# Graph convolution, attention and mixture-of-experts block over eight batch pairs

A Trainium2 kernel in raw Bass, and a series of changes to it. Each change is traced through the code, then its result is given.

The kernel handles 16 batch entries as 8 pairs: each pair passes through the `front` steps (normalisation, graph convolution, attention, routing) and then through an FFN of 12 chunks, of which 8 are routed. `run` gives every compute engine the same order: the front of pair 0, a device loop that interleaves the front of pair p with the FFN of pair p - 1, and the FFN of pair 7. The sync engine loads `x_s` and stores `y_out`, while TensorE fills three ring banks of PSUM and the banks `num`, `g_ps`, `u_ps` and `d_ps`. Each `Signal` is a semaphore raised by 1 by every named instruction, and `at(pair, name)` is the count that stands for that instruction. Two opening memsets of `carrier` raise `ffn_dve.sem` by 1 and `out_stored` by 32, and the waits on those semaphores include these offsets.

## The inputs

The reference program's inputs, by name, type and shape:

~~~text
x: float32 [16, 256, 16, 16]
L0_conv_cheb: float32 [3, 256, 256]
L0_conv_Theta: float32 [3, 16, 16]
L0_conv_W1: float32 [16]
L0_conv_W2: float32 [16, 16]
L0_conv_W3: float32 [16]
L0_conv_b_s: float32 [1, 256, 256]
L0_conv_V_s: float32 [256, 256]
L0_conv_U1: float32 [256]
L0_conv_U2: float32 [16, 256]
L0_conv_U3: float32 [16]
L0_conv_b_e: float32 [1, 16, 16]
L0_conv_V_e: float32 [16, 16]
L0_conv_tw: float32 [16, 16, 1, 3]
L0_conv_tb: float32 [16]
L0_conv_rw: float32 [16, 16]
L0_conv_rb: float32 [16]
L0_conv_gamma: float32 [16]
L0_conv_beta: float32 [16]
L1_attn_Wq: float32 [256, 256]
L1_attn_Wk: float32 [256, 256]
L1_attn_Wv: float32 [256, 256]
L1_attn_Wo: float32 [256, 256]
L1_attn_bo: float32 [256]
L1_ffn_router_w: float32 [16, 256]
L1_ffn_correction_bias: float32 [16]
L1_ffn_gate_w: float32 [16, 256, 64]
L1_ffn_up_w: float32 [16, 256, 64]
L1_ffn_down_w: float32 [16, 64, 256]
L1_ffn_shared_gate_w: float32 [512, 256]
L1_ffn_shared_up_w: float32 [512, 256]
L1_ffn_shared_down_w: float32 [256, 512]
~~~

## The kernel

This version passes the check below. Parts that the changes do not touch are left out, as marked.

~~~python
import concourse.bass as bass
from concourse import mybir
from contextlib import ExitStack
F32 = mybir.dt.float32
F32R = mybir.dt.float32r
ALU = mybir.AluOpType
ACT = mybir.ActivationFunctionType
AX = mybir.AxisListType
P = 128
B = 16
N = 256
T = 16
L = 256
PAIRS = B // 2
HEADS = 16
EXPERTS = 16
HIDDEN = 64
SHARED = 512
FF = EXPERTS * HIDDEN + SHARED
CHUNKS = FF // P
ROUTED = EXPERTS * HIDDEN // P
BIG = 3e30
UNCHOSEN = -1e30
FILLER = -2e30
SMALL = {}
CONST = {}
def columns(table, parts):
    at = 0
    for name, width in parts:
        table[name] = (at, at + width)
        at += width
    return at
N_SMALL = columns(SMALL, [("u1", 256), ("u2", 256), ("u3", 1), ("w3", 1), ("w2", 16), ("w1", 1), ("ve", 16),
                          ("be", 16), ("tb", 16), ("rb", 16), ("gamma", 16), ("beta", 16), ("bo", 2),
                          ("router", 32), ("corr", 16)])
N_CONST = columns(CONST, [("ident", 128), ("mean8", 128), ("heads16", 128), ("causal", 128), ("even", 1), ("odd", 1),
                          ("halves", 32), ("head", 8), ("diag8", 8)])
class Signal:
    def __init__(self, sem, names, start=0):
        self.sem, self.names, self.start = sem, names, start
        self.turn = 0
    def at(self, pair, name):
        return pair * len(self.names) + self.names.index(name) + 1 + self.start
    def mark(self, name):
        assert self.names[self.turn % len(self.names)] == name, (name, self.names[self.turn % len(self.names)])
        self.turn += 1
        return self.sem, 1
FRONT = [("gn", 3), ("xT0", 1), ("xT1", 1), ("R", .5), ("y000", 0), ("M", .5), ("y001", 0), ("prod", 1), ("y010", 0),
         ("Epre", 2.5), ("y011", 0), ("Erep", 1.5), ("y100", 0), ("lr", 1.5), ("y101", 0), ("p2_0", 0), ("p2_1", 1),
         ("y110", 0), ("sp0", 0), ("y111", .5), ("sp1", 1.5), ("st0", 1), ("st1", 1), ("o0", 0), ("o1", 0.5), ("tc0", 0), ("tc1", 12),
         ("tok0", 1), ("tok1", 3), ("xl0", 0), ("xl1", 1), ("k0", 0), ("k1", 0), ("q0", 0), ("q1", 0), ("v0", 0), ("v1", 1),
         ("kt", 0.5), ("kv", 0), ("dent", 1), ("rd0", 0), ("rd1", 0), ("P0", 1), ("P1", 1.5), ("wo0", 0), ("wo1", 1),
         ("tk0", 1), ("tk1", 3), ("xn0", 0), ("xn1", 0), ("lg", 1.5), ("rt", 4), ("cb", 0)]
FRONT_NAMES = [name for name, _ in FRONT]
def ffn_steps():
    steps = []
    for j in range(CHUNKS):
        steps.append(("gu", j))
        if j < ROUTED:
            steps.append(("cm", j))
        if j:
            steps.append(("dn", j - 1))
    return steps + [("dn", CHUNKS - 1), ("out", 0)]
def schedule():
    ffn = ffn_steps()
    total = sum(w for _, w in FRONT)
    out, used, placed = [], 0.0, 0
    barrier = FRONT_NAMES.index("xn0")
    last_gu = ffn.index(("gu", CHUNKS - 1)) + 1
    for i, (name, weight) in enumerate(FRONT):
        if i == barrier:
# ... lines 72 to 75 left out
        used += weight
        while placed < min(len(ffn), round(used / total * len(ffn))):
            out.append(ffn[placed])
            placed += 1
    out += ffn[placed:]
    return out
SCORES = [f"s{b}{lc}{j}" for b in range(2) for lc in range(2) for j in range(4)]
TILES = [n for n in FRONT_NAMES[:FRONT_NAMES.index("P0")]] + SCORES + FRONT_NAMES[FRONT_NAMES.index("P1") + 1:]
RING = 3
SLOTS = -(-len(TILES) // RING) * RING
def graph_attention_moe(nc, x, out, small, consts, spread_rows, cheb, theta, tconv, vsT, bsT, wqkvT, woT, gateT, upT, down):
    x_v = x.rearrange("(p b) (c n) f t -> p b n c (f t)", b=2, n=P)
    out_v = out.rearrange("(p b) (c n) f t -> p b n c (f t)", b=2, n=P)
    with ExitStack() as ctx:
        def sb(name, shape, dt=F32):
            return ctx.enter_context(nc.sbuf_tensor(name, shape, dt))
        def sem(name):
            return ctx.enter_context(nc.semaphore(name))
        sm = sb("small_parameters", [P, N_SMALL])
        cs = sb("constants", [P, N_CONST])
        cheb_s = sb("cheb_s", [P, 3, 2, N])
        theta_s = sb("theta_s", [P, 4, 8, T])
        tconv_s = sb("tconv_s", [P, 10, T])
        vs_s = sb("vs_s", [P, 2, N])
        bs_s = sb("bs_s", [P, 2, N])
        u3blk = sb("u3blk", [P, 8])
        ve_h = sb("ve_h", [T, 4, T])
        carrier = sb("carrier", [1, 2])
        iw1 = sb("iw1", [T, 18])
        biasy = sb("biasy", [P, T])
        wqkv_h = sb("wqkv_h", [P, 2, 768], F32R)
        wqkv_l = sb("wqkv_l", [P, 2, 768], F32R)
        wo_s = sb("wo_s", [P, 2, N])
        router_h = sb("router_h", [P, 2, P], F32R)
        router_l = sb("router_l", [P, 2, P], F32R)
        gate_h = sb("gate_h", [P, 2, FF], F32R)
        gate_l = sb("gate_l", [P, 2, FF], F32R)
        up_h = sb("up_h", [P, 2, FF], F32R)
        up_l = sb("up_l", [P, 2, FF], F32R)
        down_h = sb("down_h", [P, CHUNKS, N], F32R)
# ... lines 116 to 122 left out
        def small_at(name, rows=P):
            a, b = SMALL[name]
            return sm[0:rows, a:b]
        def const_at(name, rows=P):
            a, b = CONST[name]
            return cs[0:rows, a:b]
        ident = const_at("ident")
        x_s = sb("x_s", [P, 2, 2, L])
# ... lines 131 to 147 left out
        def part(*shape):
            size = 1
            for s in shape:
                size *= s
            a = place[0]
            place[0] += size
            v = shared[:, a:a + size]
            names = "abcd"[:len(shape)]
            if len(shape) == 1:
                return v
            return v.rearrange(f"p ({' '.join(names)}) -> p {' '.join(names)}", **{n: s for n, s in zip(names, shape)})
        xg = part(2, 2, L)
        sT = part(2, 2, N)
# ... lines 161 to 228 left out
        bank = [ctx.enter_context(nc.psum_tensor(f"ring{i}", [P, 512], F32)) for i in range(RING)]
        num = ctx.enter_context(nc.psum_tensor("num", [P, 512], F32))
        g_ps = ctx.enter_context(nc.psum_tensor("g_ps", [P, 512], F32))
        u_ps = ctx.enter_context(nc.psum_tensor("u_ps", [P, 512], F32))
        d_ps = [ctx.enter_context(nc.psum_tensor(f"d_ps{m}", [P, 512], F32)) for m in range(2)]
        def tile(name):
            return bank[TILES.index(name) % RING]
        load = {n: sem("load_" + n) for n in ("small", "graph", "blocks")}
        x_loaded = sem("x_loaded")
        piece_loaded = [sem(f"piece_loaded{i}") for i in range(2)]
        piece_high = sem("piece_high")
        piece_low = sem("piece_low")
        out_stored = sem("out_stored")
        prep_dve = sem("prep_dve")
        prep_act = sem("prep_act")
        prep_pool = sem("prep_pool")
        prep_pe = sem("prep_pe")
        BI = ["0", "1"]
        filled = Signal(sem("bank_filled"), TILES)
        conv_dve = Signal(sem("conv_by_dve"), (
            [f"bn{q}" for q in range(4)] + [f"ag{q}" for q in range(4)] + ["msq", "m2", "gm", "gsq", "gvar"]
            + [f"xg{q}" for q in range(4)] + ["L00", "L01", "L10", "L11", "Lm", "R", "y000", "M", "y001", "te", "y010",
# ... lines 251 to 253 left out
            + ["sum0", "mean0", "sub0", "sum1", "mean1", "sub1", "vs0", "vv0", "vs1", "vv1", "n10", "n20", "n30", "n11", "n21", "n31"]))
        conv_act = Signal(sem("conv_by_act"), (
            ["xT0", "xT1", "y000", "y001", "thE", "y010", "expE", "y011", "y100", "l2", "r2", "y101", "th0", "th1", "y110", "ex00", "ex01", "y111",
             "ex10", "ex11", "sg0", "sg1", "relu0", "relu1", "sq0", "sq1"]))
        conv_pool = Signal(sem("conv_by_pool"), ["rstd", "xb", "vr0", "vr1"])
        norm_names = [f"bs{q}" for q in range(4)] + [f"ba{q}" for q in range(4)] + ["ve"] + [f"nm{q}" for q in range(4)] + ["lo0", "lo1"]
        attn_dve = Signal(sem("attn_by_dve"), norm_names + [
            "kmin0", "k0", "kmin1", "k1", "scan00", "scan01", "scan10", "scan11", "qmin0", "q0", "zq0", "qmin1", "q1", "zq1", "kvm", "da", "dr"]
            + [f"{n}" for n in SCORES[:8]] + ["at0"] + [f"{n}" for n in SCORES[8:]] + ["at1", "x20", "x21"])
        attn_act = Signal(sem("attn_by_act"), ["hi0", "hi1", "ek0", "ek1", "eq0", "eq1", "qe0", "qo0", "qe1", "qo1",
                                               "ve0", "vo0", "ve1", "vo1", "kt", "rdx", "rd0", "rd1"])
        attn_pool = Signal(sem("attn_by_pool"), ["rstd"])
        route_dve = Signal(sem("route_by_dve"), norm_names + [
            "one", "sig", "sb", "p1", "p2", "p3", "gs"] + [f"gx{q}" for q in range(4)] + ["gt"] + [f"gr{q}" for q in range(4)]
            + ["gn", "es"] + [f"ex{q}" for q in range(4)] + ["et"] + [f"er{q}" for q in range(4)]
            + ["ws", "wsum", "weps", "wrec", "wn", "wh", "wl"])
        route_act = Signal(sem("route_by_act"), ["hi0", "hi1", "lg", "eneg", "cb"])
        route_pool = Signal(sem("route_by_pool"), ["rstd"])
        pv_done = Signal(sem("pv_by_pe"), SCORES)
        ffn_pe = Signal(sem("ffn_by_pe"), [f"{k}{j}" for k, j in sum(([("g", j), ("u", j)] if k == "gu" else [(k, j)] for k, j in ffn_steps() if k != "out"), [])])
        fd = []
        fa = []
        for k, j in ffn_steps():
            if k == "gu":
                fd.append(f"h{j}")
                fa.append(f"si{j}")
            if k == "cm":
                fd.append(f"w{j}")
            if k == "cm" or k == "gu" and j >= ROUTED:
                fd.append(f"lo{j}")
                fa.append(f"hi{j}")
            if k == "out":
                fd += ["out0", "out1"]
        ffn_dve = Signal(sem("ffn_by_dve"), fd, start=1)
        ffn_act = Signal(sem("ffn_by_act"), fa)
        x2_kept = Signal(sem("x2_kept_by_pool"), ["x2k"])
        READ_OUT = {"gn": [(conv_dve, "gm")], "R": [(conv_dve, "R")], "M": [(conv_dve, "M")], "prod": [(conv_dve, "te")],
                    "Epre": [(conv_dve, "esub")], "Erep": [(conv_dve, "WE")], "lr": [(conv_act, "r2")],
                    "kt": [(attn_act, "kt")], "kv": [(attn_dve, "kvm")], "dent": [(attn_dve, "da")],
                    "lg": [(route_act, "lg")], "rt": [(route_act, "eneg")], "cb": [(route_act, "cb")]}
        for b in BI:
            READ_OUT["xT" + b] = [(conv_act, "xT" + b)]
            READ_OUT["p2_" + b] = [(conv_dve, "pb" + b)]
            READ_OUT["sp" + b] = [(conv_act, f"ex{b}1")]
            READ_OUT["st" + b] = [(conv_dve, f"A{b}2")]
            READ_OUT["o" + b] = [(conv_act, "sg" + b)]
# ... lines 300 to 314 left out
        def wait_bank(eng, p, name):
            slot = TILES.index(name)
            slot -= RING
            if slot < 0:
                if isinstance(p, int) and p == 0:
                    return
                slot += SLOTS
                if slot >= len(TILES):
                    slot -= RING
                p = p - 1
            for signal, result in READ_OUT[TILES[slot]]:
                eng.wait_ge(signal.sem, signal.at(p, result))
        def carry(dve):
            dve.memset(carrier[:, 0:1], 0.0)
        def mm3(eng, ps, wh, wl, xh, xl, start, stop):
            eng.matmul(ps, wh, xh, start=start, stop=False)
            eng.matmul(ps, wh, xl, start=False, stop=False)
            return eng.matmul(ps, wl, xh, start=False, stop=stop)
        def run(body):
            eng, front, ffn = body
            for name in FRONT_NAMES:
                front(0, name)
            with eng.Fori(1, PAIRS) as p:
                for kind, what in schedule():
                    if kind == "front":
                        front(p, what)
                    else:
                        ffn(p - 1, kind, what)
            for kind, what in ffn_steps():
                ffn(PAIRS - 1, kind, what)
        PIECES = [(wqkvT.rearrange("(c j) k -> j c k", j=P), wqkv_h[:, :, :], wqkv_l[:, :, :])]
        for w, high, low in ((gateT, gate_h, gate_l), (upT, up_h, up_l)):
# ... lines 347 to 351 left out
        SPLIT_AT = ["xT1", "Epre", "lr", "p2_1", "sp1", "st1", "tc1"]
        def piece(i):
            if i == len(PIECES) - 1:
                return scratch[0:32, 1536 * (i % 2):1536 * (i % 2) + 1024].rearrange("p (j m) -> p j m", m=P)
            v = scratch[:, 1536 * (i % 2):1536 * (i % 2) + 1536]
            c = {0: 2, 5: CHUNKS // 2, 6: CHUNKS // 2}.get(i)
            return v.rearrange("p (c n) -> p c n", c=c) if c else v
        block = ctx.enter_context(nc.Block())
        @block.sync
        def _(sp):
            for b in range(2):
                sp.dma_start(x_s[:, b], x_v[0, b]).then_inc(x_loaded, 16)
            sp.dma_start(cs[:, :], consts).then_inc(load["small"], 16)
            sp.dma_start(sm[:, :], small).then_inc(load["small"], 16)
            sp.wait_ge(prep_pool, 2)
            for t in range(8):
                rows = slice(16 * t, 16 * t + 16)
                sp.dma_start(theta_s[rows, :, t, :], theta).then_inc(load["blocks"], 16)
                sp.dma_start(tconv_s[rows, t:t + 3, :], tconv).then_inc(load["blocks"], 16)
            sp.dma_start(vs_s[:, :, :], vsT.rearrange("(c j) k -> j c k", j=P)).then_inc(load["graph"], 16)
            sp.dma_start(bs_s[:, :, :], bsT.rearrange("(c j) k -> j c k", j=P)).then_inc(load["graph"], 16)
            for k in range(3):
                sp.dma_start(cheb_s[:, k], cheb[k].rearrange("(c m) n -> m c n", m=P)).then_inc(load["graph"], 16)
            sp.dma_start(wo_s[:, :, :], woT.rearrange("(c j) k -> j c k", j=P)).then_inc(load["graph"], 16)
            for i, (src, _, _) in enumerate(PIECES):
                if i >= 2:
                    sp.wait_ge(piece_low, i - 1)
                sp.dma_start(piece(i), src).then_inc(piece_loaded[i % 2], 16)
            def prefetch(p, next_pair):
                sp.wait_ge(conv_dve.sem, conv_dve.at(p, "n31"))
                for b in range(2):
                    sp.dma_start(x_s[:, b], x_v[next_pair, b]).then_inc(x_loaded, 16)
            def store(p):
                sp.wait_ge(ffn_dve.sem, ffn_dve.at(p, "out1"))
                for b in range(2):
                    sp.dma_start(out_v[p, b], y_out[:, :, b * L:(b + 1) * L]).then_inc(out_stored, 16)
            prefetch(0, 1)
            with sp.Fori(1, PAIRS - 1) as p:
                prefetch(p, p + 1)
                store(p - 1)
            store(PAIRS - 2)
            store(PAIRS - 1)
            sp.wait_ge(out_stored, 32 * PAIRS + 32)
        @block.gpsimd
        def _(pool):
            pool.memset(theta_s[:, :, :, :], 0.0).then_inc(prep_pool, 1)
            pool.memset(tconv_s[:, :, :], 0.0).then_inc(prep_pool, 1)
            pool.memset(minus_half[:, :], -0.5).then_inc(prep_pool, 1)
            pool.memset(one[:, :], 1.0).then_inc(prep_pool, 1)
            pool.memset(ab[:, :, :], 0.0).then_inc(prep_pool, 1)
            pool.memset(v_s[:, :, :, :, :], 0.0).then_inc(prep_pool, 1)
            pool.memset(gs[:, :, :], FILLER).then_inc(prep_pool, 1)
            pool.memset(gtake[:, :, :], FILLER).then_inc(prep_pool, 1)
            pool.memset(es[:, :, :], FILLER).then_inc(prep_pool, 1)
            pool.memset(etake[:, :, :], FILLER).then_inc(prep_pool, 1)
            pool.wait_ge(prep_pool, 4)
            pool.wait_ge(load["small"], 32)
            def front(p, name):
                if name == "gn":
                    pool.wait_ge(conv_dve.sem, conv_dve.at(p, "gvar"))
                    pool.tensor_tensor(grstd[:, :], gvar[:, :], minus_half[:, 0:4], ALU.pow).then_inc(*conv_pool.mark("rstd"))
                if name == "xT0":
                    pool.wait_ge(conv_dve.sem, conv_dve.at(p, "xg3"))
                    beta = small_at("beta").unsqueeze(1).to_broadcast([P, 64, T])
                    v = x_s[:, :, :, :].rearrange("p b c (f t) -> p (b c f) t", t=T)
                    pool.tensor_tensor(v, v, beta, ALU.add).then_inc(*conv_pool.mark("xb"))
                if name in ("tc0", "tc1"):
                    b = int(name[2])
                    pool.wait_ge(conv_dve.sem, conv_dve.at(p, f"vv{b}"))
                    pool.tensor_tensor(vrstd[:, b], vsum[:, b], minus_half[:, :], ALU.pow).then_inc(*conv_pool.mark(f"vr{b}"))
                if name == "tok1":
                    pool.wait_ge(attn_dve.sem, attn_dve.at(p, "ve"))
                    pool.tensor_tensor(trs[:, :], tve[:, :], minus_half[:, 0:4], ALU.pow).then_inc(*attn_pool.mark("rstd"))
                if name == "tk1":
                    pool.wait_ge(route_dve.sem, route_dve.at(p, "ve"))
                    pool.tensor_tensor(trs[:, :], tve[:, :], minus_half[:, 0:4], ALU.pow).then_inc(*route_pool.mark("rstd"))
            def ffn(p, kind, j):
                if (kind, j) == ("gu", 0):
                    pool.wait_ge(attn_dve.sem, attn_dve.at(p, "x21"))
                    pool.wait_ge(ffn_dve.sem, ffn_dve.at(p, "h0") - 1)
                    pool.tensor_tensor(x2k[:, :, :], x2[:, :, :], one[:, 0:1].unsqueeze(1).to_broadcast([P, 2, 512]), ALU.mult).then_inc(*x2_kept.mark("x2k"))
            run((pool, front, ffn))
        @block.scalar
        def _(act):
            act.wait_ge(load["small"], 32)
            act.wait_ge(prep_dve, 1)
            act.activation(router_h[:, :, 0:16], small_at("router").rearrange("p (c e) -> p c e", c=2), ACT.Copy).then_inc(prep_act, 1)
            def split(i):
                act.wait_ge(piece_loaded[i % 2], 16 * (i // 2 + 1))
                act.activation(PIECES[i][1], piece(i), ACT.Copy).then_inc(piece_high, 1)
            split(0)
            def heads(ps, c):
                return ps.rearrange("p (lc j e) -> p (lc j) e", lc=2, e=32)[:, :, 16 * c:16 * c + 16]
            def front(p, name):
                t = tile(name) if name in TILES else None
                if name in TILES:
                    act_reads = name[:2] in ("xT", "y0", "y1", "lr", "sp", "xl", "xn", "rd", "lg", "rt", "cb", "kt") or name in (
                        "Epre", "o0", "o1", "q0", "q1", "k0", "k1", "v0", "v1")
                    if act_reads and name != "Epre" and name[:2] != "sp":
                        act.wait_ge(filled.sem, filled.at(p, name))
                if name in ("xT0", "xT1"):
# ... lines 453 to 521 left out
                if isinstance(p, int) and name in SPLIT_AT:
                    split(SPLIT_AT.index(name) + 1)
            def ffn(p, kind, j):
                if kind == "gu":
                    act.wait_ge(ffn_pe.sem, ffn_pe.at(p, f"g{j}"))
                    act.activation(sl, g_ps[:, :], ACT.Silu).then_inc(*ffn_act.mark(f"si{j}"))
                if kind == "cm" or kind == "gu" and j >= ROUTED:
                    act.wait_ge(ffn_dve.sem, ffn_dve.at(p, f"w{j}" if j < ROUTED else f"h{j}"))
                    act.activation(hh[:, j % 2, :], hb, ACT.Copy).then_inc(*ffn_act.mark(f"hi{j}"))
            run((act, front, ffn))
        @block.vector
        def _(dve):
            dve.memset(carrier[:, 0:1], 0.0).then_inc(ffn_dve.sem, 1)
            dve.memset(carrier[:, 1:2], 0.0).then_inc(out_stored, 32)
            dve.memset(router_h[:, :, :].bitcast(F32), 0.0).then_inc(prep_dve, 1)
            dve.memset(router_l[:, :, :].bitcast(F32), 0.0).then_inc(prep_dve, 1)
            dve.wait_ge(load["small"], 32)
            dve.tensor_scalar(u3blk[:, :], const_at("diag8"), small_at("u3"), None, ALU.mult).then_inc(prep_dve, 1)
            dve.tensor_scalar(ve_h[:, :, :], small_at("ve", T).unsqueeze(1).to_broadcast([T, 4, T]), 0.5, None, ALU.mult).then_inc(prep_dve, 1)
            dve.tensor_copy(iw1[:, 0:16], const_at("ident", T)[:, 0:16]).then_inc(prep_dve, 1)
            dve.tensor_copy(iw1[:, 16:17], small_at("w1", T)).then_inc(prep_dve, 1)
            dve.tensor_copy(iw1[:, 17:18], small_at("w1", T)).then_inc(prep_dve, 1)
            dve.tensor_tensor(biasy[:, :], small_at("tb"), small_at("rb"), ALU.add).then_inc(prep_dve, 1)
            dve.wait_ge(load["graph"], 96)
            dve.tensor_scalar(vs_s[:, :, :], vs_s[:, :, :], 0.5, None, ALU.mult).then_inc(prep_dve, 1)
            dve.wait_ge(prep_act, 1)
# ... lines 548 to 552 left out
            def split(i):
                _, high, low = PIECES[i]
                if low is not None:
                    dve.wait_ge(piece_high, i + 1)
                    dve.tensor_tensor(low, piece(i), high.bitcast(F32), ALU.subtract).then_inc(piece_low, 1)
            split(0)
            def layer_stats(p, sig, t, b):
                for lc in range(2):
                    q = 2 * b + lc
                    dve.bn_stats(tst[:, q, :], t[:, lc * N:(lc + 1) * N]).then_inc(*sig.mark(f"bs{q}"))
            def layer_norm(p, sig, pool_sig, tiles):
                dve.wait_ge(sig.sem, sig.at(p, "bs3"))
                carry(dve)
                for q in range(4):
                    dve.bn_aggr(tmv[:, q, :], tst[:, q, :]).then_inc(*sig.mark(f"ba{q}"))
                dve.wait_ge(sig.sem, sig.at(p, "ba3"))
                dve.tensor_scalar(tve[:, :], tmv[:, :, 1], 1e-5, None, ALU.add).then_inc(*sig.mark("ve"))
                dve.wait_ge(pool_sig.sem, pool_sig.at(p, "rstd"))
                for q in range(4):
                    dve.tensor_scalar(xt[:, q // 2, q % 2, :], tile(tiles[q // 2])[:, (q % 2) * N:(q % 2 + 1) * N],
                                      tmv[:, q, 0:1], trs[:, q:q + 1], ALU.subtract, ALU.mult).then_inc(*sig.mark(f"nm{q}"))
            def own(sig, p, name):
                dve.wait_ge(sig.sem, sig.at(p, name))
            def front(p, name):
# ... lines 577 to 580 left out
                if name == "gn":
# ... lines 582 to 584 left out
                    own(cv, p, "bn3")
                    carry(dve)
                    for q in range(4):
                        dve.bn_aggr(mv[:, q, :], stats[:, q, :]).then_inc(*cv.mark(f"ag{q}"))
# ... lines 589 to 660 left out
                if name == "tc1":
                    def by_time(v):
                        return v.rearrange("p m (t o) -> p m o t", o=T)
                    def per_row(v):
                        return v.rearrange("p (m o) -> p m o", m=2).unsqueeze(2).to_broadcast([P, 2, T, T])
                    for b in range(2):
                        dve.wait_ge(conv_act.sem, conv_act.at(p, f"relu{b}"))
# ... lines 668 to 721 left out
                if name in ("P0", "P1"):
                    b = int(name[1])
                    for n in SCORES[8 * b:8 * b + 8]:
                        i = SCORES.index(n)
                        if i >= 3:
                            dve.wait_ge(pv_done.sem, pv_done.at(p, SCORES[i - 3]))
# ... lines 728 to 750 left out
                if isinstance(p, int) and name in SPLIT_AT:
                    split(SPLIT_AT.index(name) + 1)
            def route(p):
                rt = route_dve
# ... lines 755 to 762 left out
                dve.tensor_tensor(pairs[:, :, 0:3], g[:, :, 0:3], g[:, :, 1:4], ALU.add).then_inc(*rt.mark("p1"))
                dve.tensor_tensor(pairs[:, :, 3:5], g[:, :, 0:2], g[:, :, 2:4], ALU.add).then_inc(*rt.mark("p2"))
                dve.tensor_tensor(pairs[:, :, 5:6], g[:, :, 0:1], g[:, :, 3:4], ALU.add).then_inc(*rt.mark("p3"))
                own(rt, p, "p3")
                dve.tensor_reduce(gs[:, :, 0:4], pairs[:, :, :].rearrange("p (q g) s -> p q g s", q=4), AX.X, ALU.max).then_inc(*rt.mark("gs"))
                own(rt, p, "gs")
                carry(dve)
                for q in range(4):
                    dve.max(gtop[:, q, :], gs[:, q, :]).then_inc(*rt.mark(f"gx{q}"))
                own(rt, p, "gx3")
                dve.tensor_copy(gtake[:, :, 0:2], gtop[:, :, 0:2]).then_inc(*rt.mark("gt"))
                own(rt, p, "gt")
                carry(dve)
                for q in range(4):
                    dve.match_replace(gmark[:, q, :], gtake[:, q, :], gs[:, q, :], BIG).then_inc(*rt.mark(f"gr{q}"))
                own(rt, p, "gr3")
                dve.tensor_scalar(gneg[:, :, :], gmark[:, :, 0:4], BIG / 2, UNCHOSEN, ALU.is_lt, ALU.mult).then_inc(*rt.mark("gn"))
                own(rt, p, "gn")
                dve.tensor_tensor(es[:, :, 0:16].rearrange("p q (g e) -> p q g e", e=4), scb[:, :, :].rearrange("p q (g e) -> p q g e", e=4),
                                  gneg[:, :, :].unsqueeze(3).to_broadcast([P, 4, 4, 4]), ALU.add).then_inc(*rt.mark("es"))
                own(rt, p, "es")
                carry(dve)
                for q in range(4):
                    dve.max(etop[:, q, :], es[:, q, 0:16]).then_inc(*rt.mark(f"ex{q}"))
                own(rt, p, "ex3")
                dve.tensor_copy(etake[:, :, 0:4], etop[:, :, 0:4]).then_inc(*rt.mark("et"))
                own(rt, p, "et")
                carry(dve)
                for q in range(4):
                    dve.match_replace(emark[:, q, :], etake[:, q, :], es[:, q, :], BIG).then_inc(*rt.mark(f"er{q}"))
                own(rt, p, "er3")
                dve.scalar_tensor_tensor(wsel[:, :, :], emark[:, :, 0:16], BIG / 2, sc[:, :, :], ALU.is_ge, ALU.mult).then_inc(*rt.mark("ws"))
                own(rt, p, "ws")
                dve.tensor_reduce(wsum[:, :], wsel[:, :, :], AX.X, ALU.add).then_inc(*rt.mark("wsum"))
                own(rt, p, "wsum")
                dve.tensor_scalar(wsum[:, :], wsum[:, :], 1e-20, None, ALU.add).then_inc(*rt.mark("weps"))
                own(rt, p, "weps")
                dve.reciprocal(wsum[:, :], wsum[:, :]).then_inc(*rt.mark("wrec"))
                own(rt, p, "wrec")
                dve.tensor_tensor(wsel[:, :, :], wsel[:, :, :], wsum[:, :].unsqueeze(2).to_broadcast([P, 4, EXPERTS]), ALU.mult).then_inc(*rt.mark("wn"))
                own(rt, p, "wn")
                dve.tensor_copy(whl[:, :, 0, :], wsel[:, :, :]).then_inc(*rt.mark("wh"))
                own(rt, p, "wh")
                dve.tensor_tensor(whl[:, :, 1, :], wsel[:, :, :], whl[:, :, 0, :].bitcast(F32), ALU.subtract).then_inc(*rt.mark("wl"))
            def ffn(p, kind, j):
                if kind == "gu":
                    dve.wait_ge(ffn_pe.sem, ffn_pe.at(p, f"u{j}"))
                    dve.wait_ge(ffn_act.sem, ffn_act.at(p, f"si{j}"))
                    dve.wait_ge(ffn_dve.sem, ffn_dve.at(p, f"h{j}") - 1)
                    dve.tensor_tensor(hb, sl, u_ps[:, :], ALU.mult).then_inc(*ffn_dve.mark(f"h{j}"))
                if kind == "cm":
                    dve.wait_ge(ffn_pe.sem, ffn_pe.at(p, f"cm{j}"))
                    dve.wait_ge(ffn_dve.sem, ffn_dve.at(p, f"h{j}"))
                    dve.tensor_tensor(hb, hb, g_ps[:, :], ALU.mult).then_inc(*ffn_dve.mark(f"w{j}"))
                if kind == "cm" or kind == "gu" and j >= ROUTED:
                    dve.wait_ge(ffn_act.sem, ffn_act.at(p, f"hi{j}"))
                    dve.tensor_tensor(hl[:, j % 2, :], hb, hh[:, j % 2, :].bitcast(F32), ALU.subtract).then_inc(*ffn_dve.mark(f"lo{j}"))
                if kind == "out":
                    dve.wait_ge(ffn_pe.sem, ffn_pe.at(p, f"dn{CHUNKS - 1}"))
                    dve.wait_ge(x2_kept.sem, x2_kept.at(p, "x2k"))
                    dve.wait_ge(out_stored, 32 * p + 32)
                    for m in range(2):
                        dve.tensor_tensor(y_out[:, m, :], d_ps[m][:, :], x2k[:, m, :], ALU.add).then_inc(*ffn_dve.mark(f"out{m}"))
            run((dve, front, ffn))
        @block.tensor
        def _(pe):
            pe.wait_ge(load["small"], 32)
            pe.wait_ge(load["blocks"], 256)
            pe.wait_ge(prep_dve, 10)
            pe.wait_ge(prep_pool, 10)
            f32 = filled
            def split_products(t, cols, rhs_h, rhs_l, wh, wl):
                for k in range(2):
                    last = mm3(pe, t, wh[:, k, cols], wl[:, k, cols], rhs_h[:, k, :], rhs_l[:, k, :], k == 0, k == 1)
                return last
            def scores(p, n):
                b, lc, j = map(int, n[1:])
                wait_bank(pe, p, n)
                rows, cols = slice(32 * j, 32 * j + 32), slice(b * L + lc * P, b * L + lc * P + P)
                for c in range(2):
                    for odd in range(2):
                        last = pe.matmul(tile(n)[:, (2 * c + odd) * P:(2 * c + odd + 1) * P], k_f[rows, c, cols],
                                         (q_o if odd else q_e)[rows, c, cols], start=True, stop=True, tile_position=(32 * j, 0))
                last.then_inc(*filled.mark(n))
            def weigh(p, n):
                b, lc, j = map(int, n[1:])
                pe.wait_ge(attn_dve.sem, attn_dve.at(p, n))
                rows = slice(32 * j, 32 * j + 32)
                i = SCORES.index(n)
                for c in range(2):
                    for odd in range(2):
                        last = pe.matmul(num[rows, c * L + lc * P:c * L + lc * P + P], v_s[:, b, lc, 4 * c + j, 16 * odd:16 * odd + 32],
                                         p_s[:, i % 3, (2 * c + odd) * P:(2 * c + odd + 1) * P], start=(lc == 0 and c == 0 and odd == 0),
                                         stop=(odd == 1), skip_group_check=True, tile_position=(0, 32 * j))
                last.then_inc(*pv_done.mark(n))
# ... lines 858 to 1039 left out
            def ffn(p, kind, j):
                if kind == "gu":
                    cols = slice(j * P, (j + 1) * P)
                    if j == 0:
                        pe.wait_ge(route_act.sem, route_act.at(p, "cb"))
                        if not isinstance(p, int):
                            pe.wait_ge(piece_low, len(PIECES) - 1)
                            pe.wait_ge(piece_high, len(PIECES))
                    if j:
                        pe.wait_ge(ffn_dve.sem, ffn_dve.at(p, f"w{j - 1}" if j - 1 < ROUTED else f"h{j - 1}"))
                    split_products(g_ps[:, :], cols, xf_h, xf_l, gate_h, gate_l).then_inc(*ffn_pe.mark(f"g{j}"))
                    split_products(u_ps[:, :], cols, xf_h, xf_l, up_h, up_l).then_inc(*ffn_pe.mark(f"u{j}"))
                if kind == "cm":
                    pe.wait_ge(ffn_act.sem, ffn_act.at(p, f"si{j}"))
                    pe.matmul(g_ps[:, :], spread[:, j, :], comb[:, :], start=True, stop=True).then_inc(*ffn_pe.mark(f"cm{j}"))
                if kind == "dn":
                    pe.wait_ge(ffn_dve.sem, ffn_dve.at(p, f"lo{j}"))
                    for m in range(2):
                        last = mm3(pe, d_ps[m][:, :], down_h[:, j, m * P:(m + 1) * P], down_l[:, j, m * P:(m + 1) * P],
                                   hh[:, j % 2, :], hl[:, j % 2, :], j == 0, j == CHUNKS - 1)
                    last.then_inc(*ffn_pe.mark(f"dn{j}"))
            run((pe, front, ffn))
def kernel(**inputs):
# ... lines 1063 to 1068 left out
    def rows(v):
        return _np.broadcast_to(v, (P, v.shape[-1]))
    def by_tf(v):
        return _np.concatenate([v] * 8, axis=0)
    def short(v):
        full = _np.zeros((P, v.shape[1]), f32)
        full[:v.shape[0]] = v
        return full
    u2 = a["L0_conv_U2"].T.reshape(2, P, 1, T)
    u2 = _np.broadcast_to(u2, (2, P, 8, T)).transpose(1, 0, 2, 3).reshape(P, 256)
# ... lines 1079 to 1106 left out
    for name, v in given.items():
        v = _np.ascontiguousarray(v)
        arrays[f"in_{name}"] = v
        args[name] = nc.dram_tensor(f"in_{name}", v.shape, _mybir.dt.from_np(v.dtype), kind="ExternalInput").ap()
    args["out"] = nc.dram_tensor("out_x", a["x"].shape, F32, kind="ExternalOutput").ap()
# ... lines 1112 to 1115 left out
~~~

## The check

Each version is built for the chip and then run in the instruction-level simulator with its race detector on. The run must end, and the outputs must be finite and agree with the reference within bounds. A version can fail by a data race (a PSUM bank conflict among them), a semaphore race, a deadlock, NaN or inf, wrong values, a read of memory that it has not written, or a refusal by the build. The simulator fills memory that was never written with NaN and refuses most reads of bytes that still belong to an earlier tile.

## Change 1, to the kernel above

~~~diff
--- before.py
+++ after.py
@@ -820,7 +820,7 @@
                 if kind == "out":
                     dve.wait_ge(ffn_pe.sem, ffn_pe.at(p, f"dn{CHUNKS - 1}"))
                     dve.wait_ge(x2_kept.sem, x2_kept.at(p, "x2k"))
-                    dve.wait_ge(out_stored, 32 * p + 32)
+                    dve.wait_ge(out_stored, 32 * p)
                     for m in range(2):
                         dve.tensor_tensor(y_out[:, m, :], d_ps[m][:, :], x2k[:, m, :], ALU.add).then_inc(*ffn_dve.mark(f"out{m}"))
             run((dve, front, ffn))
~~~

The vector engine's wait on `out_stored` before the two `y_out` additions drops from `32 * p + 32` to `32 * p`, while the opening memset of `carrier[:, 1:2]` still adds 32. Two things are to be checked: whether the new count is reached only after both stores of the previous pair have read `y_out`, and whether pair 0's additions need no store to have finished.

`store(p)` issues two DMAs that read `y_out`, each with `.then_inc(out_stored, 16)`, so every pair adds 32. The memset of `carrier[:, 1:2]` adds another 32 at the start. With both DMAs of `store(p - 1)` landed the semaphore stands at 32 + 32p. The changed line asks for `32 * p`, which is the count after `store(p - 2)`.

For pair 1 the wait is for 32, and the memset alone has supplied that. `store(0)` starts once `ffn_dve.at(0, "out1")` is reached, and its two DMAs then read `y_out`. When the vector engine comes to pair 1's `out` step, its wait passes without either DMA having finished, and `dve.tensor_tensor(y_out[:, m, :], ...)` overwrites the bytes they read. Only a count of 64 would stand for both.

Pair 0 is in order: its wait is for 0, and the first store begins only behind pair 0's own `out1`. From pair 1 on, the write of `y_out` is unordered against the store's reads, which is a data race.

Verdict: it fails with a data race.

Result: the version failed with a data race.

~~~text
RaceCondition: Single-core race (core 0)
WRITE(scratch) without proper synchronization with prior op READ(scratch) that updates out_stored to 48, but this WRITE only waited on out_stored >= 0. The prior op is SDMA packets on HWDGE queue of SP (qSPDynamicHW) engines 0,1,2,3,4,5,6,7,8,9,10,11,12,13,14,15 (#38 on engine 0).
Prior Instruction I-129 :  SP DMACopy out=[dt.float32@out_x_set:R[SP_tmp_127][[256, 128], [32768, 2], [1, 256]], R64[SP_bcreg1_lo:SP_bcreg1_hi]] in=[dt.float32@scratch_set+1024:[[3072, 128], [512, 2], [1, 256]], R64[SP_bcreg1_lo:SP_bcreg1_hi]] queue=qSPDynamicHW mode=Copy oob_is_err=True cce_op=AluOpType.bypass single_packet=False ant_dge_precooked=True  update:S[out_stored]+=16
[cut]
~~~

## Change 2, to the kernel above

~~~diff
--- before.py
+++ after.py
@@ -100,7 +100,7 @@
         bs_s = sb("bs_s", [P, 2, N])
         u3blk = sb("u3blk", [P, 8])
         ve_h = sb("ve_h", [T, 4, T])
-        carrier = sb("carrier", [1, 2])
+        carrier = sb("carrier", [1, 1])
         iw1 = sb("iw1", [T, 18])
         biasy = sb("biasy", [P, T])
         wqkv_h = sb("wqkv_h", [P, 2, 768], F32R)
@@ -284,7 +284,7 @@
                 fa.append(f"hi{j}")
             if k == "out":
                 fd += ["out0", "out1"]
-        ffn_dve = Signal(sem("ffn_by_dve"), fd, start=1)
+        ffn_dve = Signal(sem("ffn_by_dve"), fd)
         ffn_act = Signal(sem("ffn_by_act"), fa)
         x2_kept = Signal(sem("x2_kept_by_pool"), ["x2k"])
         READ_OUT = {"gn": [(conv_dve, "gm")], "R": [(conv_dve, "R")], "M": [(conv_dve, "M")], "prod": [(conv_dve, "te")],
@@ -325,7 +325,7 @@
             for signal, result in READ_OUT[TILES[slot]]:
                 eng.wait_ge(signal.sem, signal.at(p, result))
         def carry(dve):
-            dve.memset(carrier[:, 0:1], 0.0)
+            dve.memset(carrier[:, :], 0.0)
         def mm3(eng, ps, wh, wl, xh, xl, start, stop):
             eng.matmul(ps, wh, xh, start=start, stop=False)
             eng.matmul(ps, wh, xl, start=False, stop=False)
@@ -391,7 +391,7 @@
                 store(p - 1)
             store(PAIRS - 2)
             store(PAIRS - 1)
-            sp.wait_ge(out_stored, 32 * PAIRS + 32)
+            sp.wait_ge(out_stored, 32 * PAIRS)
         @block.gpsimd
         def _(pool):
             pool.memset(theta_s[:, :, :, :], 0.0).then_inc(prep_pool, 1)
@@ -531,8 +531,6 @@
             run((act, front, ffn))
         @block.vector
         def _(dve):
-            dve.memset(carrier[:, 0:1], 0.0).then_inc(ffn_dve.sem, 1)
-            dve.memset(carrier[:, 1:2], 0.0).then_inc(out_stored, 32)
             dve.memset(router_h[:, :, :].bitcast(F32), 0.0).then_inc(prep_dve, 1)
             dve.memset(router_l[:, :, :].bitcast(F32), 0.0).then_inc(prep_dve, 1)
             dve.wait_ge(load["small"], 32)
@@ -820,7 +818,7 @@
                 if kind == "out":
                     dve.wait_ge(ffn_pe.sem, ffn_pe.at(p, f"dn{CHUNKS - 1}"))
                     dve.wait_ge(x2_kept.sem, x2_kept.at(p, "x2k"))
-                    dve.wait_ge(out_stored, 32 * p + 32)
+                    dve.wait_ge(out_stored, 32 * p)
                     for m in range(2):
                         dve.tensor_tensor(y_out[:, m, :], d_ps[m][:, :], x2k[:, m, :], ALU.add).then_inc(*ffn_dve.mark(f"out{m}"))
             run((dve, front, ffn))
~~~

The two opening `carrier` memsets that raise `ffn_dve.sem` and `out_stored` go, the offsets of 1 and 32 leave the counts, and `carrier` becomes one column. Two things are to be checked: whether every wait on `out_stored` still stands for the same finished stores of `y_out`, and whether every wait through `ffn_dve.at`, including those with `- 1`, still stands for the same vector instruction.

`out_stored` is now raised only by the two DMAs of each `store`, 16 apiece. After `store(p - 1)` the full count is 32p, the value in `dve.wait_ge(out_stored, 32 * p)`. `store(p)` begins only after `ffn_dve.at(p, "out1")`, so no later store can fill that count early. Pair 0 waits for 0 and has no store before it. The sync engine's last wait, `32 * PAIRS`, is 256, the sum of all 8 stores.

`fd` holds 34 names: 12 `h`, 8 `w`, 12 `lo` and 2 `out`. Each marked instruction adds 1. The memset's 1 and `start=1` leave together, so `at(p, name)` equals the number of increments up to and including that instruction.

`ffn_dve.at(p, "h0") - 1` is 34p: the increment of `out1` of pair p - 1 completes it, and for pair 0 it is 0, so neither Pool nor the vector engine blocks. `ffn_dve.at(p, "h1") - 1` is 34p + 3, which is `lo0`. In `carry`, `carrier[:, :]` is the one column allocated.

Verdict: it passes the check.

Result: the version passed the check.

## Change 3, to the kernel above

~~~diff
--- before.py
+++ after.py
@@ -391,7 +391,7 @@
                 store(p - 1)
             store(PAIRS - 2)
             store(PAIRS - 1)
-            sp.wait_ge(out_stored, 32 * PAIRS + 32)
+            sp.wait_ge(out_stored, 32 * PAIRS)
         @block.gpsimd
         def _(pool):
             pool.memset(theta_s[:, :, :, :], 0.0).then_inc(prep_pool, 1)
~~~

The sync engine's last wait on `out_stored` drops from `32 * PAIRS + 32` to `32 * PAIRS`, and the vector engine's opening increment of 32 stays. Two things are to be checked: whether the kernel cannot end before both DMAs of `store(PAIRS - 1)` have landed in `out`, and whether the vector engine's own waits on `out_stored` still match the increments they count.

The memset of `carrier[:, 1:2]` adds 32 to `out_stored`, and each of the 8 stores adds 2 × 16. The total is 32 + 256 = 288. The new last wait, `32 * PAIRS`, is 256, which is the memset plus seven stores.

`store(PAIRS - 1)` waits for `ffn_dve.at(p, "out1")` of pair 7 before it issues its two DMAs. Ahead of those additions the vector engine passes `dve.wait_ge(out_stored, 32 * p + 32)`, which for p = 7 is 256. The semaphore therefore already stands at 256 when the last two DMAs are issued. The sync engine's closing wait passes at once, and its program ends there with both transfers into `out` still open.

The vector engine's own waits still match: `32 * p + 32` is the memset's 32 plus the 32p of stores 0 to p - 1. Its highest value is that same 256, so it does not cover the last store either. The program can end with the final two increments of `out_stored` unawaited, a semaphore race, and the last pair's output not known to have landed.

Verdict: it fails with a semaphore race.

Result: the version failed with a semaphore race.

~~~text
SemaphoreRace: The program ends on core 0 but no engine of the core is ordered after these semaphore increments. Wait for each on core 0 before the program ends (a plain Pool drain also waits for Pool's own DMAs):
  semaphore $108 out_stored: SP (I-141) (incremented it to 272), SP (I-142) (incremented it to 288)
~~~

## Change 4, on top of change 2

~~~diff
--- before.py
+++ after.py
@@ -36,11 +36,11 @@
 N_CONST = columns(CONST, [("ident", 128), ("mean8", 128), ("heads16", 128), ("causal", 128), ("even", 1), ("odd", 1),
                           ("halves", 32), ("head", 8), ("diag8", 8)])
 class Signal:
-    def __init__(self, sem, names, start=0):
-        self.sem, self.names, self.start = sem, names, start
+    def __init__(self, sem, names):
+        self.sem, self.names = sem, names
         self.turn = 0
     def at(self, pair, name):
-        return pair * len(self.names) + self.names.index(name) + 1 + self.start
+        return pair * len(self.names) + self.names.index(name) + 1
     def mark(self, name):
         assert self.names[self.turn % len(self.names)] == name, (name, self.names[self.turn % len(self.names)])
         self.turn += 1
@@ -770,7 +770,6 @@
                 own(rt, p, "gx3")
                 dve.tensor_copy(gtake[:, :, 0:2], gtop[:, :, 0:2]).then_inc(*rt.mark("gt"))
                 own(rt, p, "gt")
-                carry(dve)
                 for q in range(4):
                     dve.match_replace(gmark[:, q, :], gtake[:, q, :], gs[:, q, :], BIG).then_inc(*rt.mark(f"gr{q}"))
                 own(rt, p, "gr3")
@@ -779,13 +778,11 @@
                 dve.tensor_tensor(es[:, :, 0:16].rearrange("p q (g e) -> p q g e", e=4), scb[:, :, :].rearrange("p q (g e) -> p q g e", e=4),
                                   gneg[:, :, :].unsqueeze(3).to_broadcast([P, 4, 4, 4]), ALU.add).then_inc(*rt.mark("es"))
                 own(rt, p, "es")
-                carry(dve)
                 for q in range(4):
                     dve.max(etop[:, q, :], es[:, q, 0:16]).then_inc(*rt.mark(f"ex{q}"))
                 own(rt, p, "ex3")
                 dve.tensor_copy(etake[:, :, 0:4], etop[:, :, 0:4]).then_inc(*rt.mark("et"))
                 own(rt, p, "et")
-                carry(dve)
                 for q in range(4):
                     dve.match_replace(emark[:, q, :], etake[:, q, :], es[:, q, :], BIG).then_inc(*rt.mark(f"er{q}"))
                 own(rt, p, "er3")
~~~

The `start` parameter leaves `Signal`, and three `carry(dve)` calls in `route` are removed. Two things are to be checked: whether the `own` waits alone order the writes of `gtake`, `es` and `etake` before the `match_replace` and `max` instructions that read them, and whether no remaining `Signal` needs an offset in the counts that `at` returns.

`route_dve` has 49 names. `gt` is the 27th, so `own(rt, p, "gt")` waits for 49p + 27, which needs the increment of the `tensor_copy` into `gtake`; the four `match_replace` that read `gtake` follow. `es` is the 33rd, and the four `max` stand behind 49p + 33. `et` is the 38th, and the `match_replace` that read `etake` stand behind 49p + 38. The removed memsets wrote only `carrier` and had no `then_inc`, so neither data nor counts move. Each wait now precedes the first reader directly, and the other three follow it on a queue that the Trainium skill's page "PSUM — Partial Sum Buffer" calls strict FIFO. The four results of a group go to distinct `q`.

In the version it starts from, `ffn_dve` is built as `Signal(sem("ffn_by_dve"), fd)`, and the memset that raised its semaphore outside `mark` is gone. `mark` returns `self.sem, 1`, so once k marked instructions have completed the count is k. `at` returns `pair * len(self.names) + self.names.index(name) + 1`, the same k. The default `start=0` added nothing.

Verdict: it passes the check.

Result: the version passed the check.
